# A change to a kernel

A Trainium2 kernel in Tile for eight cores. Each change is traced through the code before it is run; then its result is given, and at the end why.

## The inputs

From the reference program:

~~~python
kernel_name = 'mk_adaln_d1_jaxref_r4_ba4b26'
~~~

The reference program's inputs, by name, type and shape, before any split over the cores:

~~~text
L0_attn_inputs: bfloat16 [8, 1024, 256]
L0_attn_w_in: bfloat16 [768, 256]
L0_attn_w_out: bfloat16 [256, 256]
L0_attn_b_out: bfloat16 [256]
L0_ffn_W_r: bfloat16 [256, 256]
L0_ffn_W_k: bfloat16 [256, 256]
L0_ffn_W_v: bfloat16 [256, 256]
L0_ffn_mu_r: bfloat16 [256]
L0_ffn_mu_k: bfloat16 [256]
L0_c: bfloat16 [8, 256]
L0_wmod: bfloat16 [256, 1536]
~~~

## The kernel

This version passes the check below.

~~~python
import concourse.bass as bass
import concourse.tile as tile
from concourse import mybir
from concourse.libnrt import ArmIdentity, get_dma_mask_from_physical, logical_to_physical_core_id
BF = mybir.dt.bfloat16
F32 = mybir.dt.float32
ALU = mybir.AluOpType
ACT = mybir.ActivationFunctionType
AX = ("core_a", "core_b", "hbm")
NB = 8
H, HD = 16, 16
EPS = 1e-5
def input_shard_spec():
    return {"L0_attn_inputs": (AX, None, None), "L0_c": (AX, None)}
def _target(arm):
    base = arm.logical - arm.logical % 8
    phys = logical_to_physical_core_id(base)
    return phys, ArmIdentity(phys, n=128).pa
def kernel(tc, ins, outs):
    nc = tc.nc
    x_d, w_in_d, w_out_d, b_out_d = (ins[k] for k in ("L0_attn_inputs", "L0_attn_w_in", "L0_attn_w_out", "L0_attn_b_out"))
    wr_d, wk_d, wv_d = ins["L0_ffn_W_r"], ins["L0_ffn_W_k"], ins["L0_ffn_W_v"]
    mur_d, muk_d, c_d, wmod_d = ins["L0_ffn_mu_r"], ins["L0_ffn_mu_k"], ins["L0_c"], ins["L0_wmod"]
    out_d = outs[0]
    RING = 2
    LAG = 4
    import contextlib
    with contextlib.ExitStack() as st:
        cst = st.enter_context(tc.sbuf_pool(name="cst", bufs=1))
        wk = st.enter_context(tc.sbuf_pool(name="wk", bufs=3))
        pp = st.enter_context(tc.sbuf_pool(name="pp", bufs=LAG + 3))
        ps_s = st.enter_context(tc.psum_pool(name="ps_s", bufs=RING))
        ps_a = st.enter_context(tc.psum_pool(name="ps_a", bufs=1))
        ps_m = st.enter_context(tc.psum_pool(name="ps_m", bufs=7 - 2 * RING))
        st.enter_context(tc.manual_schedule())
        xs = cst.tile([128, NB, 256], BF, name="xs")
        xv = x_d[0, :, :].rearrange("(b p) d -> p b d", p=128)
        win = cst.tile([128, 6, 256], BF, name="win")
        wiv = w_in_d[:, :].rearrange("(k p) d -> p k d", p=128)
        wmod = cst.tile([128, 2, 1536], BF, name="wmod")
        wmv = wmod_d[:, :].rearrange("(k p) e -> p k e", p=128)
        ccol = cst.tile([128, 2], BF, name="ccol")
        bcol = cst.tile([128, 2], BF, name="bcol")
        mur = cst.tile([128, 2], BF, name="mur")
        muk = cst.tile([128, 2], BF, name="muk")
        wout = cst.tile([128, 2, 256], BF, name="wout")
        wr = cst.tile([128, 2, 256], BF, name="wr")
        wkk = cst.tile([128, 2, 256], BF, name="wkk")
        wv = cst.tile([128, 2, 256], BF, name="wv")
        nc.sync.dma_start(out=ccol[:], in_=c_d[0, :].rearrange("(k p) -> p k", p=128))
        nc.sync.dma_start(out=xs[:, 0:2, :], in_=xv[:, 0:2, :])
        nc.scalar.dma_start(out=win[:, 0:4, :], in_=wiv[:, 0:4, :])
        nc.sync.dma_start(out=wmod[:, :, 0:512], in_=wmv[:, :, 0:512])
        nc.scalar.dma_start(out=win[:, 4:6, :], in_=wiv[:, 4:6, :])
        nc.sync.dma_start(out=xs[:, 2:4, :], in_=xv[:, 2:4, :])
        nc.sync.dma_start(out=wmod[:, :, 512:1536], in_=wmv[:, :, 512:1536])
        for t, d in ((bcol, b_out_d), (mur, mur_d), (muk, muk_d)):
            nc.sync.dma_start(out=t[:], in_=d[:].rearrange("(k p) -> p k", p=128))
        for t, d in ((wout, w_out_d), (wr, wr_d), (wkk, wk_d), (wv, wv_d)):
            nc.sync.dma_start(out=t[:], in_=d[:, :].rearrange("(k p) d -> p k d", p=128))
        nc.sync.dma_start(out=xs[:, 4:8, :], in_=xv[:, 4:8, :])
        onesb = cst.tile([128, 512], BF, name="onesb")
        nc.vector.memset(onesb[:], 1.0)
        ident = cst.tile([128, 128], BF, name="ident")
        nc.gpsimd.affine_select(out=ident[:], in_=onesb[:, 0:128], compare_op=ALU.is_equal, fill=0.0, base=0,
                                pattern=[[-1, 128]], channel_multiplier=1)
        neghalf = cst.tile([128, 4], F32, name="neghalf")
        nc.gpsimd.memset(neghalf[:], -0.5)
        hm4 = cst.tile([128, 2, 4], F32, name="hm4")
        nc.gpsimd.memset(hm4[:], 0.25)
        nc.gpsimd.affine_select(out=hm4[:], in_=hm4[:], compare_op=ALU.is_ge, fill=0.0, base=0,
                                pattern=[[-16, 2], [-32, 4]], channel_multiplier=1)
        nc.gpsimd.affine_select(out=hm4[:], in_=hm4[:], compare_op=ALU.is_ge, fill=0.0, base=15,
                                pattern=[[16, 2], [32, 4]], channel_multiplier=-1)
        hm = cst.tile([128, 2], F32, name="hm")
        nc.vector.tensor_reduce(out=hm[:], in_=hm4[:], op=ALU.max, axis=mybir.AxisListType.X)
        KT = cst.tile([128, 2, 1024], BF, name="KT")
        QM = cst.tile([128, NB, 2, 2, 128], BF, name="QM")
        V = cst.tile([128, NB, H, HD + 1], BF, name="V")
        h2T = cst.tile([128, 2, 1026], BF, name="h2T")
        xb = cst.tile([128, NB, 256], BF, name="xb")
        y = cst.tile([128, NB, 256], BF, name="y")
        rec = cst.tile([128, NB, H], F32, name="rec")
        recv = cst.tile([128, 8, NB, 256], BF, name="recv")
        wu = ps_s.tile([128, 512], F32, name="wu", tag="S")
        for _ in range(9):
            nc.tensor.matmul(wu[:], lhsT=onesb[:, 0:128], rhs=onesb[:], start=True, stop=True)
        th = cst.tile([128, 2], F32, name="th")
        nc.scalar.activation(out=th[:], in_=ccol[:], func=ACT.Tanh, scale=0.5)
        ch = cst.tile([128, 2], F32, name="ch")
        nc.vector.tensor_scalar(out=ch[:], in0=ccol[:], scalar1=0.5, scalar2=None, op0=ALU.mult)
        silf = cst.tile([128, 2], F32, name="silf")
        nc.vector.scalar_tensor_tensor(out=silf[:], in0=th[:], scalar=1.0, in1=ch[:], op0=ALU.add, op1=ALU.mult)
        sil = cst.tile([128, 2, 2], BF, name="sil")
        nc.vector.tensor_copy(out=sil[:, :, 0], in_=silf[:])
        nc.vector.tensor_tensor(out=sil[:, :, 1], in0=silf[:], in1=sil[:, :, 0], op=ALU.subtract)
        def mod_cols(lo, hi):
            pm = ps_m.tile([128, hi - lo], F32, name="pmod", tag="m")
            for m in range(lo, hi):
                for k in range(2):
                    for s in range(2):
                        nc.tensor.matmul(pm[:, m - lo:m - lo + 1], lhsT=wmod[:, k, m * 128:(m + 1) * 128],
                                         rhs=sil[:, k, s:s + 1], start=(k + s == 0), stop=(k + s == 2))
            return pm
        modT = cst.tile([128, 12], F32, name="modT")
        winT = cst.tile([128, 2, 768], BF, name="winT")
        def ln_stats(src, name):
            st6 = wk.tile([128, 6], F32, name=name + "st", tag=name + "st")
            nc.vector.bn_stats(out=st6[:], in_=src)
            mv = wk.tile([128, 2], F32, name=name + "mv", tag=name + "mv")
            nc.vector.bn_aggr(out=mv[:], in_=st6[:])
            ve = wk.tile([128, 1], F32, name=name + "ve", tag=name + "ve")
            nc.vector.tensor_scalar(out=ve[:], in0=mv[:, 1:2], scalar1=EPS, scalar2=None, op0=ALU.add)
            rs = wk.tile([128, 1], F32, name=name + "rs", tag=name + "rs")
            nc.gpsimd.tensor_tensor(out=rs[:], in0=ve[:], in1=neghalf[:, 0:1], op=ALU.pow)
            return mv, rs
        def ln_apply(src, mv, rs, name):
            xn = wk.tile([128, 256], BF, name=name + "xn", tag=name + "xn")
            nc.vector.tensor_scalar(out=xn[:], in0=src, scalar1=mv[:, 0:1], scalar2=rs[:], op0=ALU.subtract, op1=ALU.mult)
            return xn
        def to_T(xn, dst, sc, bi, name):
            pt = ps_m.tile([128, 2, 128], BF, name=name, tag="m")
            for k in range(2):
                nc.tensor.transpose(pt[:, k, :], xn[:, k * 128:(k + 1) * 128], ident[:])
            for k in range(2):
                nc.vector.tensor_scalar(out=dst(k), in0=pt[:, k, :], scalar1=sc[:, k:k + 1], scalar2=bi[:, k:k + 1],
                                        op0=ALU.mult, op1=ALU.add)
        def prep(i, stats=None):
            if stats is None:
                stats = ln_stats(xs[:, i, :], "l1")
                yield
                yield
            xn = ln_apply(xs[:, i, :], *stats, "l1")
            yield
            hT = wk.tile([128, 2, 128], BF, name="hT", tag="hT")
            to_T(xn, lambda k: hT[:, k, :], modT[:, 2:4], modT[:, 0:2], "phT")
            yield
            pk = ps_m.tile([128, 2, 2, 128], F32, name="pqk", tag="m")
            for s in range(2):
                for g in range(2):
                    for k in range(2):
                        nc.tensor.matmul(pk[:, s, g, :], lhsT=winT[:, k, s * 256 + g * 128:s * 256 + (g + 1) * 128], rhs=hT[:, k, :],
                                         start=(k == 0), stop=(k == 1))
            for e in range(2):
                nc.vector.tensor_scalar(out=QM[:, i, :, e, :], in0=pk[:, 0, :, :], scalar1=hm[:, e:e + 1], scalar2=None, op0=ALU.mult)
            nc.vector.tensor_copy(out=KT[:, :, i * 128:(i + 1) * 128], in_=pk[:, 1, :, :])
            yield
            pv = ps_m.tile([128, 256], F32, name="pv", tag="m")
            for k in range(2):
                nc.tensor.matmul(pv[:], lhsT=hT[:, k, :], rhs=winT[:, k, 512:768], start=(k == 0), stop=(k == 1))
            nc.vector.tensor_copy(out=V[:, i, :, 0:HD], in_=pv[:].rearrange("p (h d) -> p h d", h=H))
            yield
        W = {}
        gates = cst.tile([128, 4], F32, name="gates")
        mus = cst.tile([128, 8], F32, name="mus")
        bbc = cst.tile([128, 256], BF, name="bbc")
        def weights2():
            pm = mod_cols(4, 12)
            nc.vector.tensor_copy(out=modT[:, 4:12], in_=pm[:])
            yield
            nc.vector.tensor_scalar(out=modT[:, 8:10], in0=modT[:, 8:10], scalar1=1.0, scalar2=None, op0=ALU.add)
            sgs, abs_ = [], []
            for o, m, f in ((0, 4, 1.0), (2, 10, 0.5)):
                sg = cst.tile([128, 2], F32, name=f"sg{o}")
                nc.vector.tensor_scalar(out=sg[:], in0=modT[:, m:m + 2], scalar1=0.0, scalar2=2.0 * f, op0=ALU.is_ge, op1=ALU.mult)
                ab = cst.tile([128, 2], F32, name=f"ab{o}")
                nc.vector.tensor_scalar(out=ab[:], in0=modT[:, m:m + 2], scalar1=-1.0, scalar2=0.25, op0=ALU.mult, op1=ALU.max)
                sgs.append(sg), abs_.append(ab)
            for o, m, f in ((0, 4, 1.0), (2, 10, 0.5)):
                nc.vector.tensor_tensor(out=abs_[o // 2][:], in0=modT[:, m:m + 2], in1=abs_[o // 2][:], op=ALU.max)
            for o, m in ((0, mur), (4, muk)):
                nc.vector.tensor_copy(out=mus[:, o:o + 2], in_=m[:])
                nc.vector.tensor_scalar(out=mus[:, o + 2:o + 4], in0=m[:], scalar1=-1.0, scalar2=1.0, op0=ALU.mult, op1=ALU.add)
            for o, m, f in ((0, 4, 1.0), (2, 10, 0.5)):
                nc.vector.scalar_tensor_tensor(out=gates[:, o:o + 2], in0=sgs[o // 2][:], scalar=-f, in1=abs_[o // 2][:], op0=ALU.add, op1=ALU.mult)
            yield
            bg = cst.tile([128, 2], F32, name="bg")
            nc.vector.tensor_tensor(out=bg[:], in0=bcol[:], in1=gates[:, 0:2], op=ALU.mult)
            bls = []
            for k in range(2):
                bl = cst.tile([128, 128], BF, name=f"bl{k}")
                nc.vector.tensor_scalar(out=bl[:], in0=onesb[:, 0:128], scalar1=bg[:, k:k + 1], scalar2=None, op0=ALU.mult)
                bls.append(bl)
            yield
            pb = ps_m.tile([128, 256], F32, name="pb", tag="m")
            for k in range(2):
                nc.tensor.matmul(pb[:, k * 128:(k + 1) * 128], lhsT=bls[k][:], rhs=ident[:], start=True, stop=True)
            nc.vector.tensor_copy(out=bbc[:], in_=pb[:])
            yield
            def tr(src, name):
                pt = ps_m.tile([128, 2, 256], BF, name=name, tag="m")
                for k in range(2):
                    for e in range(2):
                        nc.tensor.transpose(pt[:, k, e * 128:(e + 1) * 128], src[:, e, k * 128:(k + 1) * 128], ident[:])
                return pt
            for src, o, name in ((wout, 0, "woT"), (wv, 2, "wvT")):
                g = cst.tile([128, 2, 256], BF, name=name + "g")
                for e in range(2):
                    nc.vector.tensor_scalar(out=g[:, e, :], in0=src[:, e, :], scalar1=gates[:, o + e:o + e + 1], scalar2=None, op0=ALU.mult)
                yield
                pt = tr(g, name + "p")
                t = cst.tile([128, 2, 256], BF, name=name)
                nc.vector.tensor_copy(out=t[:], in_=pt[:])
                W[name] = t
                yield
            for src, o, name in ((wkk, 4, "wkT"), (wr, 0, "wrT")):
                pt = tr(src, name + "p")
                W[name] = [cst.tile([128, 2, 256], BF, name=f"{name}{s}") for s in range(2)]
                for s in range(2):
                    for k in range(2):
                        nc.vector.tensor_scalar(out=W[name][s][:, k, :], in0=pt[:, k, :], scalar1=mus[:, o + 2 * s + k:o + 2 * s + k + 1], scalar2=None, op0=ALU.mult)
                    if s == 0:
                        yield
                yield
        A = {}
        def normalise(i, acc):
            nc.vector.reciprocal(out=rec[:, i, :], in_=acc[:, :, HD])
            A[i] = cst.tile([128, H, HD], BF, name=f"A{i}")
            nc.vector.tensor_tensor(out=A[i][:], in0=acc[:, :, 0:HD], in1=rec[:, i, :].unsqueeze(2).to_broadcast([128, H, HD]), op=ALU.mult)
        def post(i):
            pt = ps_m.tile([128, 2, 128], BF, name="paT", tag="m")
            Af = A[i][:].rearrange("p h d -> p (h d)")
            for k in range(2):
                nc.tensor.transpose(pt[:, k, :], Af[:, k * 128:(k + 1) * 128], ident[:])
            aT = wk.tile([128, 2, 128], BF, name="aT", tag="aT")
            nc.vector.tensor_copy(out=aT[:], in_=pt[:])
            nc.gpsimd.tensor_tensor(out=xb[:, i, :], in0=xs[:, i, :], in1=bbc[:], op=ALU.add)
            yield
            po = ps_m.tile([128, 256], F32, name="po", tag="m")
            for k in range(2):
                nc.tensor.matmul(po[:], lhsT=aT[:, k, :], rhs=W["woT"][:, k, :], start=(k == 0), stop=(k == 1))
            x1 = wk.tile([128, 256], BF, name="x1", tag="x1")
            nc.vector.tensor_tensor(out=x1[:], in0=po[:], in1=xb[:, i, :], op=ALU.add)
            stats = ln_stats(x1[:], "l2")
            yield
            yield
            xn = ln_apply(x1[:], *stats, "l2")
            yield
            o = 2 + i * 128
            to_T(xn, lambda k: h2T[:, k, o:o + 128], modT[:, 8:10], modT[:, 6:8], "ph2T")
            yield
            pk = ps_m.tile([128, 2, 128], F32, name="pfk", tag="m")
            for d in range(2):
                n = 0
                for s in range(2):
                    for k in range(2):
                        nc.tensor.matmul(pk[:, d, :], lhsT=W["wkT"][s][:, k, d * 128:(d + 1) * 128], rhs=h2T[:, k, o - s:o - s + 128], start=(n == 0), stop=(n == 3))
                        n += 1
            kr = wk.tile([128, 2, 128], BF, name="kr", tag="kr")
            nc.vector.tensor_scalar(out=kr[:], in0=pk[:], scalar1=0.0, scalar2=None, op0=ALU.max)
            k2 = wk.tile([128, 2, 128], BF, name="k2", tag="k2")
            nc.vector.tensor_tensor(out=k2[:], in0=kr[:], in1=kr[:], op=ALU.mult)
            yield
            pr = ps_m.tile([128, 256], F32, name="pfr", tag="m")
            n = 0
            for s in range(2):
                for k in range(2):
                    nc.tensor.matmul(pr[:], lhsT=h2T[:, k, o - s:o - s + 128], rhs=W["wrT"][s][:, k, :], start=(n == 0), stop=(n == 3))
                    n += 1
            t = wk.tile([128, 256], BF, name="t", tag="t")
            nc.scalar.activation(out=t[:], in_=pr[:], func=ACT.Tanh, scale=0.5)
            yield
            pv = ps_m.tile([128, 256], F32, name="pfv", tag="m")
            for d in range(2):
                nc.tensor.matmul(pv[:], lhsT=k2[:, d, :], rhs=W["wvT"][:, d, :], start=(d == 0), stop=(d == 1))
            u = wk.tile([128, 256], BF, name="u", tag="u")
            nc.vector.scalar_tensor_tensor(out=u[:], in0=t[:], scalar=1.0, in1=pv[:], op0=ALU.add, op1=ALU.mult)
            nc.vector.tensor_tensor(out=y[:, i, :], in0=x1[:], in1=u[:], op=ALU.add)
            yield
        ov = out_d[:, :, :].rearrange("r (b p) d -> p r b d", p=128)
        with tc.collective(replica_groups=[list(range(8))], shared_outs=[recv[:]], sems=NB) as cc:
            def send(i):
                for arm in tc.SwitchCoreId([mybir.EngineType.Pool, mybir.EngineType.SP], n=128):
                    phys, pa = _target(arm)
                    r = arm.logical % 8
                    if r:
                        cc.remote_dma(recv[:, r, i, :], y[:, i, :], remote_sem=cc.sems[i], pid=pa.pnc, routing_id=pa.rid,
                                      dma_engine_mask=get_dma_mask_from_physical(int(arm), phys))
                    else:
                        if i == 0:
                            cc.wait_entry_barrier(synchronizes=[recv[:]])
                        tot = 0
                        for q in range(int(arm) // 8 * 8, int(arm) // 8 * 8 + 8):
                            if q != int(arm):
                                tot += bin(get_dma_mask_from_physical(q, int(arm))).count("1")
                        cc.wait_inc(cc.sems[i], tot, acquire=[recv[:, 1:8, i, :]])
                        nc.sync.dma_start(out=ov[:, 0, i, :], in_=y[:, i, :])
                        nc.sync.dma_start(out=ov[:, 1:8, i, :], in_=recv[:, 1:8, i, :])
            units = [(i, j, u) for i in range(NB) for j in [i] + list(range(i)) for u in range(2)]
            N = len(units)
            first_of = {i: min(n for n, x in enumerate(units) if x[0] == i) for i in range(NB)}
            last_of = {i: max(n for n, x in enumerate(units) if x[0] == i) for i in range(NB)}
            acc = {}
            pend = {}
            def scores(ns):
                S = {n: ps_s.tile([128, 2, 2, 2, 128], F32, name="S", tag="S") for n in ns}
                for g in range(2):
                    for n in ns:
                        i, j, u = units[n]
                        for tt in range(2):
                            b = 32 * (2 * u + tt)
                            nc.tensor.matmul(S[n][:, tt, g], lhsT=KT[b:b + 32, g, j * 128:(j + 1) * 128], rhs=QM[b:b + 32, i, g],
                                             start=(g == 0), stop=(g == 1), tile_position=(b, 0), skip_group_check=True)
                for n in ns:
                    i, j, u = units[n]
                    P = pp.tile([128, 2, 2, 2, 128], BF, name="P", tag="P")
                    nc.scalar.activation(out=P[:], in_=S[n][:], func=ACT.Exp)
                    if j == i:
                        nc.gpsimd.affine_select(out=P[:], in_=P[:], compare_op=ALU.is_ge, fill=0.0, base=0,
                                                pattern=[[0, 8], [1, 128]], channel_multiplier=-1)
                    pend[n] = P
            def values(n):
                i, j, u = units[n]
                P = pend.pop(n)
                if n == first_of[i]:
                    acc[i] = ps_a.tile([128, H, HD + 1], F32, name="acc", tag="acc")
                for tt in range(2):
                    for g in range(2):
                        for e in range(2):
                            h = g * 8 + (2 * u + tt) * 2 + e
                            nc.tensor.matmul(acc[i][:, h, :], lhsT=P[:, tt, g, e, :], rhs=V[:, j, h, :],
                                             start=(n == first_of[i] and tt + g + e == 0),
                                             stop=(n == last_of[i] and tt + g + e == 3), skip_group_check=True)
                if n == last_of[i]:
                    normalise(i, acc.pop(i))
            st0 = ln_stats(xs[:, 0, :], "l1")
            st1 = ln_stats(xs[:, 1, :], "l1")
            nc.gpsimd.memset(V[:, :, :, HD:HD + 1], 1.0)
            nc.gpsimd.memset(h2T[:, :, 0:2], 0.0)
            pT = [ps_s.tile([128, 4, 256], BF, name="pwT", tag="S") for k in range(1)]
            for e in range(4):
                for k in range(2):
                    nc.tensor.transpose(pT[0][:, e, k * 128:(k + 1) * 128], win[:, e, k * 128:(k + 1) * 128], ident[:])
            pm = mod_cols(0, 4)
            nc.vector.tensor_copy(out=modT[:, 0:2], in_=pm[:, 0:2])
            nc.vector.tensor_scalar(out=modT[:, 2:4], in0=pm[:, 2:4], scalar1=1.0, scalar2=None, op0=ALU.add)
            nc.scalar.activation(out=winT[:, :, 0:512].rearrange("p k (e f) -> p e k f", e=4),
                                 in_=pT[0][:].rearrange("p e (k f) -> p e k f", k=2), func=ACT.Copy)
            pT2 = ps_s.tile([128, 2, 256], BF, name="pwT2", tag="S")
            for e in range(2):
                for k in range(2):
                    nc.tensor.transpose(pT2[:, e, k * 128:(k + 1) * 128], win[:, 4 + e, k * 128:(k + 1) * 128], ident[:])
            nc.scalar.activation(out=winT[:, :, 512:768].rearrange("p k (e f) -> p e k f", e=2),
                                 in_=pT2[:].rearrange("p e (k f) -> p e k f", k=2), func=ACT.Copy)
            for _ in prep(0, st0):
                pass
            side = [("p1", prep(1, st1))]
            done = set()
            sends = []
            started = {"p1"}
            def step(rate):
                ran = 0
                for name, gen in list(side):
                    if ran >= rate:
                        break
                    try:
                        next(gen)
                        ran += 1
                    except StopIteration:
                        side.remove((name, gen))
                        done.add(name)
                        if name.startswith("o"):
                            sends.append([2, int(name[1:])])
            def drain(name):
                for nm, gen in list(side):
                    if nm == name:
                        for _ in gen:
                            pass
                        side.remove((nm, gen))
                        done.add(nm)
            n = 0
            while n < N + LAG:
                if n < N:
                    i = units[n][0]
                    if i and f"p{i}" not in done:
                        drain(f"p{i}")
                    if n == first_of[i]:
                        if i + 2 < NB:
                            side.append((f"p{i + 2}", prep(i + 2)))
                        if i == 0:
                            side.append(("w", weights2()))
                    if RING == 3:
                        if n % 2 == 0:
                            scores([n, n + 1])
                    else:
                        scores([n])
                step(2)
                if n >= LAG:
                    m = n - LAG
                    values(m)
                    if m == last_of[units[m][0]]:
                        side.append((f"o{units[m][0]}", post(units[m][0])))
                for x in list(sends):
                    x[0] -= 1
                    if x[0] <= 0:
                        send(x[1])
                        sends.remove(x)
                n += 1
            while side or sends:
                step(3)
                for x in list(sends):
                    send(x[1])
                    sends.remove(x)
~~~

## The check

Each version is built for the chip and then run in the instruction-level simulator with its race detector on. The run must end, and the outputs must be finite and agree with the reference within bounds. A version can fail by a data race, a semaphore race, a deadlock, NaN or inf, wrong values, a read of memory that it has not written, or a refusal by the build. The simulator fills memory that was never written with NaN and refuses most reads of bytes that still belong to an earlier tile. Tile gives a tile its slot at its first write; tiles of one tag take their slots in the order in which the code first writes them, while other ready work may be reordered; a deadlock over slots is found when the kernel is built.

## Change 1, to the kernel above

~~~diff
--- before.py
+++ after.py
@@ -22,7 +22,7 @@
     wr_d, wk_d, wv_d = ins["L0_ffn_W_r"], ins["L0_ffn_W_k"], ins["L0_ffn_W_v"]
     mur_d, muk_d, c_d, wmod_d = ins["L0_ffn_mu_r"], ins["L0_ffn_mu_k"], ins["L0_c"], ins["L0_wmod"]
     out_d = outs[0]
-    RING = 2
+    RING = 3
     LAG = 4
     import contextlib
     with contextlib.ExitStack() as st:
@@ -32,7 +32,7 @@
         ps_s = st.enter_context(tc.psum_pool(name="ps_s", bufs=RING))
         ps_a = st.enter_context(tc.psum_pool(name="ps_a", bufs=1))
         ps_m = st.enter_context(tc.psum_pool(name="ps_m", bufs=7 - 2 * RING))
-        st.enter_context(tc.manual_schedule())
+        pass
         xs = cst.tile([128, NB, 256], BF, name="xs")
         xv = x_d[0, :, :].rearrange("(b p) d -> p b d", p=128)
         win = cst.tile([128, 6, 256], BF, name="win")
~~~

### Trace

1. The diff, hunk by hunk.
 - Hunk 1: `RING = 2` becomes `RING = 3`. It touches `ps_s` bufs (2 to 3), `ps_m` bufs `7 - 2 * RING` (3 to 1), and the branch `if RING == 3`, which calls `scores([n, n + 1])` on even n.
 - Hunk 2: `st.enter_context(tc.manual_schedule())` becomes `pass`. The instruction order is now chosen by Tile's scheduler, and the traced order only gives dependencies and priority.

2. PSUM space. An S tile holds 2\*2\*2\*128 = 1024 fp32 = 4096 bytes, two banks. Three slots take 6. `acc` is 16\*17 = 272 fp32 = 1088 bytes, one bank. The largest "m" tile, `pqk`, is 512 fp32 = 2048 bytes, one bank, one slot. 6 + 1 + 1 = 8, and the Trainium skill gives 8 banks of 2 KiB per partition. It fits exactly.

3. The paired branch. Is every pair inside one block i? Block i has 2(i+1) units, so `first_of` is 0, 2, 6, 12, ..., 56, all even, and N = 72. At n=0 the pair is (0,0,0),(0,0,1); at n=6 it is (2,2,0),(2,2,1); the last call is at n=70 with units 70 and 71. No index reaches 72. `values(m)` with m = n-4 pops P: at n=4, P0; at n=75, P71. After the call at n=4, P0..P5 are pending, six tiles against 7 slots in `pp`.

4. S slots. The pair at n=0 uses two slots, and the pair at n=2 needs the third plus the slot of S0. S0 is freed by its Exp, which reads only S0 and writes a P slot. P slots are freed by `values`, older in code order. No circle arises there. `acc` has one slot: the first matmul of block i+1 waits for `normalise(i)`, which needs only older work.

5. Bits inside S. `S[n][:, tt, g]` covers 256 columns, and each tt is its own bank. g=0 has start and clears the bank's bits; g=1 without start overwrites columns 256..511. Both g in a bank use the same row tile b. Units n and n+1 use rows 0,32 and 64,96 in different banks, so different row tiles do not meet in one bank within this pair. The interleave by g leaves g=0 ahead of g=1 within each tile.

6. Can the freed scheduler put a start after a non-start matmul in one bank? `acc` is the sharp case: the first matmul of a block clears the bits for all 16 heads, while u=1 writes other columns. Tile tracks PSUM dependencies by bank and keeps queue order for two TensorE instructions there. The skill says MATMULs start and complete in program order. `mod_cols`, with several starts in one bank, rests on the same edges. This closes.

7. The single "m" slot. Does any "m" tile stay live while another is first written in code order? `phT`, `pqk`, `pv`, `pb`, `po`, `pfk`, `pfr`, `pfv`, `paT` and both `pmod` tiles are read before the next yield. The exception is in `weights2`: `pt = tr(src, name + "p")`, s=0 reads, then `if s == 0:` `yield`, then s=1 reads. Another generator can write its "m" tile in between, so in traced order that write would wait for a release coming after it.

8. Is that a cycle now? The s=1 reads need `pt`, `mus` (written earlier) and `W[name][1]`, a `cst` tile with its own name. None needs the blocked tile. The blocked writer is on TensorE, and the s=1 `tensor_scalar` is on Vector and ready. With hunk 2 the scheduler may take it before vector work that waits for the blocked tile. The slot is released and the next write follows. Under the old manual order this would have locked; without it, it does not.

9. Other readers of "m" tiles. `u` reads `pfv` and `t`, and `t` comes from the earlier `pfr`. `x1` reads `po` and `xb`, with `bbc` from the earlier `pb`. No reader needs a later "m" tile. The `wk` rotations keep their side-generator order, which the hunks do not alter.

10. Sends under reordering. `send(i)` reads `y[:, i, :]` and uses `cc.sems[i]`, one semaphore per i, so counts of different blocks cannot mix. `wait_entry_barrier(synchronizes=[recv[:]])` covers all of `recv`, so later `acquire=[recv[:, 1:8, i, :]]` waits stay behind it. Core 0 waits for the other cores' data. The collective's internals are not printed.

11. h2T. `o - s` reads column o-1, written by the earlier `post(i-1)` or by the memset of columns 0:2. Tile records that read after write whichever order is scheduled.

12. Weighing. The riskiest access is the s=1 read of `pt` across the yield with one "m" slot. It is closed by `pass` in place of the manual order, since that read depends on nothing blocked. A slot deadlock at build remains the main alternative. The forecast is a pass.

Verdict before the run: it passes the check (chance of passing: 66 in 100).

### Result

The version passed the check.

## Why change 1 passed

A near version deadlocked:

~~~text
concourse.bass_interp.DeadlockException: Deadlock detected!
Tile pqk_572 (needed by I-573, InstMatmult from kernel.py::142) is waiting for a slot of tag 'm' of pool 'ps_m' (bufs=1); all of that tag's slots are held by wkTp_563.
If the tiles on a line above must be live at the same time, raise bufs= for their tag or give some of them another tag.
Core 0, ins I-574, InstMatmult from kernel.py::142 deadlocked waiting for instruction I-573, InstMatmult from kernel.py::142 to start in instruction I-574
Core 0, ins I-575, InstMatmult from kernel.py::142 deadlocked waiting for instruction I-574, InstMatmult from kernel.py::142 to start in instruction I-575
[cut]
~~~

From that version to this one:

~~~diff
--- before.py
+++ after.py
@@ -33,5 +33,5 @@
         ps_a = st.enter_context(tc.psum_pool(name="ps_a", bufs=1))
         ps_m = st.enter_context(tc.psum_pool(name="ps_m", bufs=7 - 2 * RING))
-        st.enter_context(tc.manual_schedule())
+        pass
         xs = cst.tile([128, NB, 256], BF, name="xs")
         xv = x_d[0, :, :].rearrange("(b p) d -> p b d", p=128)
~~~

Change 1 makes the `ps_m` pool `7 - 2 * RING` = 1 slot deep. The place that can then break is in `weights2`: `wkTp` is written, its `s == 0` pieces are read, and `if s == 0:` yields before the `s == 1` pieces are read. Another generator's "m" tile can be traced into that gap.

The near version, with `RING = 3` but still under `tc.manual_schedule()`, failed there: "Tile pqk_572 ... is waiting for a slot of tag 'm' ... held by wkTp_563". The other half, which the printed lines of the message do not name, follows from the code and is on Vector: in traced order the copies out of `pqk`, which come before the next `yield` of `prep`, stand before the `s == 1` reads of `wkTp`. So `pqk` waits for a release behind work that waits for `pqk`.

The `pass` line removes the traced order. The `s == 1` reads need only `wkTp`, `mus` and a `cst` tile of their own, so they can run first and free the slot. The first kernel kept the manual order but had 7 - 4 = 3 slots of "m".

The deciding rule is Tile's, given with the check: same-tag tiles keep their first-write order, other ready work may be reordered. The message shows the slot wait. The simulator pass settles nothing about the chip.

The trace in hindsight. The forecast was right. Steps 7 and 8 decided it: they found the yield between the two reads of `pt`, predicted the lock under manual order and named what undoes it. The near version's message confirms the holder `wkTp` and the waiter `pqk`.

Step 10 is loose in "later `acquire=[recv[:, 1:8, i, :]]` waits stay behind it": `cc.wait_inc` only declares a count and by default executes nothing. It is the later `nc.sync.dma_start` reading `recv[:, 1:8, i, :]` that waits. That step also rested on collective internals that are not printed.

Step 4 leaves out `wu`, `pwT` and `pwT2`, which also use tag "S". The pass settles the doubt of a slot deadlock at build.

To carry over. When a change cuts a pool to one slot, look for a tile whose reads straddle a generator's `yield`, and check whether the instruction order is fixed as traced or the late reads may run before work that waits for the slot.
